# A change to a kernel

A Trainium2 kernel in raw Bass. Each change is traced through the code before it is run; then its result is given, and at the end why.

## The inputs

From the reference program:

~~~python
kernel_name = 'mk_hybrid_d2_jaxref_r8_0e72be'
~~~

The reference program's inputs, by name, type and shape:

~~~text
L0_attn_a_query: float32 [2, 1024, 256]
L0_attn_a_w_q: float32 [256, 2048]
L0_attn_a_b_q: float32 [2048]
L0_attn_a_w_k: float32 [256, 2048]
L0_attn_a_b_k: float32 [2048]
L0_attn_a_w_v: float32 [256, 2048]
L0_attn_a_b_v: float32 [2048]
L0_attn_a_w_o: float32 [2048, 256]
L0_attn_a_b_o: float32 [256]
L0_attn_b_Wk: float32 [256, 256]
L0_attn_b_Wv: float32 [256, 256]
L0_attn_b_Wo: float32 [256, 256]
L0_attn_b_ln_gamma: float32 [256]
L0_attn_b_ln_beta: float32 [256]
L0_ffn_w_gate_up: float32 [2048, 256]
L0_ffn_w_proj: float32 [256, 1024]
L1_attn_a_Wq: float32 [256, 256]
L1_attn_a_Wk: float32 [64, 256]
L1_attn_a_Wv: float32 [64, 256]
L1_attn_a_Wo: float32 [256, 256]
L1_attn_b_Wq: float32 [2048, 256]
L1_attn_b_Wk: float32 [2048, 256]
L1_attn_b_Wv: float32 [2048, 256]
L1_attn_b_Wo: float32 [256, 2048]
L1_ffn_SU_ug: float32 [256]
L1_ffn_SU_dp: float32 [1024]
L1_ffn_Wscale_ug: float32 [2048]
L1_ffn_Wscale_dp: float32 [256]
L1_ffn_W_up: float32 [1024, 256]
L1_ffn_W_gate: float32 [1024, 256]
L1_ffn_W_down: float32 [256, 1024]
~~~

## The kernel

This version passes the check below. Parts that the changes do not touch are left out, as marked.

~~~python
from contextlib import ExitStack
import concourse.bass as bass
from concourse import mybir
F32 = mybir.dt.float32
F32R = mybir.dt.float32r
BF16 = mybir.dt.bfloat16
ALU = mybir.AluOpType
ACT = mybir.ActivationFunctionType
AX = mybir.AxisListType
P = 128
BATCH, SEQ, D = 2, 1024, 256
TOK = BATCH * SEQ
NT = TOK // P
QT = SEQ // P
DC = D // P
LN_EPS = 1e-5
FLT_EPS = 2.0 ** -23
FF = 1024
FC = FF // P
HEADS = 16
DH = 128
BIG = 1e30
RAW = 12 * DH + 2 * D + 6
class Scope:
# ... lines 25 to 31 left out
    def sb(self, name, shape, dt=F32):
        return self.ctx.enter_context(self.nc.sbuf_tensor(f"{self.name}_{name}", shape, dt))
    def ps(self, name, shape, dt=F32):
        return self.ctx.enter_context(self.nc.psum_tensor(f"{self.name}_{name}", shape, dt))
    def sem(self, name):
        self.sems.append(self.nc.alloc_semaphore(f"{self.name}_{name}"))
        return self.sems[-1]
    def clear(self):
        for sem in self.sems:
# ... lines 41 to 45 left out
def layer_norm(nc, name, src, dst, consts, gamma_beta=None):
    split = isinstance(dst, list)
    with Scope(nc, name) as s:
        GT = 4
        NG = NT // GT
# ... lines 51 to 59 left out
        block = s.block()
# ... lines 61 to 88 left out
        def _(act):
            act.wait_ge(mv_done, NT)
            nc.scalar.activation(std[:, :], mv[:, :, 1], ACT.Sqrt, bias=consts["eps"][:, 0:1]).then_inc(std_done, 1)
            for g in range(NG):
                act.wait_ge(turn_done, g + 1)
                for c in range(DC):
# ... lines 95 to 97 left out
                    else:
                        op = nc.scalar.activation(out, turned[g % 2][c][:, :], ACT.Identity,
                                                  scale=gamma_beta[:, c:c + 1],
# ... lines 101 to 103 left out
        def _(pe):
            for g in range(NG):
                if g >= 2:
                    pe.wait_ge(low_done if split else copy_done, (g - 1) * DC)
                pe.wait_ge(xn_done, g * GT + GT)
                for c in range(DC):
                    for j in range(GT):
                        mm = nc.tensor.transpose(turned[g % 2][c][:, j * P:(j + 1) * P],
                                                 xn[g % 2][:, j, c * P:(c + 1) * P], consts["ident"][:, :])
                mm.then_inc(turn_done, 1)
def causal_attention(nc, name, X, consts, pack, cap_dram, slopes=None, out_bias=None, ternary=None):
# ... lines 115 to 122 left out
    with Scope(nc, name) as s:
        raw = s.sb("raw", [P, RAW])
        wqk = [[s.sb(f"wqk{e}{p}", [P, 4 * DH], F32R) for p in "hl"] for e in range(2)]
        wv = [s.sb(f"wv{p}", [P, DC, 2 * DH], F32R) for p in "hl"]
        wo = [[s.sb(f"wo{i}{p}", [P, 2, D], F32R) for p in "hl"] for i in range(2)]
        bqk = [s.sb(f"bqk{i}", [P, 4]) for i in range(2)]
        XT = [s.sb(f"XT{p}", [P, DC, SEQ], F32R) for p in "hl"]
        q = [[s.sb(f"q{i}{p}", [P, SEQ], F32R) for p in "hl"] for i in range(2)]
        k = [[s.sb(f"k{i}{p}", [P, SEQ], F32R) for p in "hl"] for i in range(2)]
        V = [[s.sb(f"V{i}{p}", [P, QT, 2 * DH], F32R) for p in "hl"] for i in range(2)]
# ... lines 133 to 158 left out
        S = [s.ps(f"S{i}", [P, SEQ]) for i in range(2)]
# ... lines 160 to 168 left out
        block = s.block()
        def others(U):
# ... lines 171 to 191 left out
            kind, g = ("pv", "o")[u % 2], (u - 4) // 2 % 4
            at = n if u >= 4 else n - 1
# ... lines 194 to 201 left out
        for U in range(-1, LAST):
# ... lines 203 to 224 left out
        def at(U):
# ... lines 226 to 339 left out
        def _(pe):
            def product(out, lhs, rhs, start=True, stop=True):
                nc.tensor.matmul(out, lhs[H], rhs[H], start=start, stop=False)
                nc.tensor.matmul(out, lhs[H], rhs[L], start=False, stop=False)
                return nc.tensor.matmul(out, lhs[L], rhs[H], start=False, stop=stop)
# ... lines 345 to 357 left out
            def turn(x):
                _, U, a = x
                u = U % QT
                if a == 0:
                    pe.wait_ge(exp_done, U + 1)
                for kt in range(4 * a, min(4 * a + 4, u + 1)):
                    mm = nc.tensor.transpose(bank(x)[:, (kt % 4) * P:(kt % 4 + 1) * P],
                                             prob[u % 4][:, kt * P:(kt + 1) * P], consts["ident"][:, :])
                return mm
            def use(x):
                kind, n, i = x
# ... lines 369 to 432 left out
        def _(act):
# ... lines 434 to 444 left out
            def high(x):
                kind, n, i = x
# ... lines 447 to 467 left out
            def scaled_out(x):
# ... lines 469 to 476 left out
                nc.scalar.activation(part[(i - 1) % 2][:, 1, :], bank(x)[:, D:2 * D], ACT.Copy,
                                     scale=rinv[:, c + 1:c + 2]).then_inc(o_out, 1)
            def exp(U):
# ... lines 480 to 483 left out
                nc.scalar.activation(prob[u % 4][:, 0:end], src[:, 0:end], ACT.Exp, bias=nmin[:, at(U):at(U) + 1],
                                     scale=-1.0, accum_out=rsum[:, at(U):at(U) + 1]).then_inc(exp_done, 1)
# ... lines 486 to 521 left out
        def _(dve):
# ... lines 523 to 532 left out
            def low(x):
                kind, n, i = x
# ... lines 535 to 585 left out
            def smallest(U):
# ... lines 587 to 589 left out
                if alibi:
# ... lines 591 to 595 left out
                    src, add = prob[u % 4][:, 0:end], slope[n % 2][:, 0:end]
                else:
                    src, add = S[u % 2][:, 0:end], cap[:, SEQ - end:SEQ]
# ... lines 599 to 634 left out
def ffn(nc, name, X, consts, w1, w2, rms, weights_in=None, convert=None):
    H, L = 0, 1
    GT = 4
    NG = NT // GT
    N = GT * P
    with Scope(nc, name) as s:
# ... lines 641 to 645 left out
        XT = [[s.sb(f"XT{i}{p}", [P, DC, N], F32R) for p in "hl"] for i in range(2)]
# ... lines 647 to 669 left out
        block = s.block()
        @block.tensor
        def _(pe):
            def product(out, terms, start, stop):
                for x, (lhs, rhs) in enumerate(terms):
                    mm = nc.tensor.matmul(out, lhs, rhs, start=start and x == 0, stop=stop and x == len(terms) - 1)
                return mm
# ... lines 677 to 691 left out
            def project(g, s):
                t, half = divmod(s, 2)
# ... lines 694 to 706 left out
            def turn(g, c):
                pe.wait_ge(xn_done, GT * (g + 1))
                if g:
                    pe.wait_ge(xl_done, DC * (g - 1) + c + 1)
                    if rms and g >= 2 and c == 0:
                        pe.wait_ge(msq_done, g - 1)
                for j in range(GT):
                    mm = nc.tensor.transpose(xp[c][:, j * P:(j + 1) * P], xn[:, j, c * P:(c + 1) * P],
                                             consts["ident"][:, :])
                mm.then_inc(xt_done, 1)
# ... lines 717 to 812 left out
        def _(dve):
# ... lines 814 to 867 left out
            for g in range(NG + 1):
                for f in range(FC):
# ... lines 870 to 885 left out
                    add = scaled_add if rms else plain_add
# ... lines 887 to 891 left out
def hadamard_weights(nc, name, consts, io, w1, w2):
    with Scope(nc, name) as s:
        NCOL = 512
# ... lines 895 to 903 left out
        w_in, dn_in, fold, mixed, done = (s.sem(x) for x in ("w_in", "dn_in", "fold", "mixed", "done"))
        block = s.block()
# ... lines 906 to 908 left out
        def _(sp):
            sp.dma_start(wdn[0][:, :, :], io["dn1"]).then_inc(dn_in, 16)
            sp.dma_start(wug[:, :, :], io["ug1"]).then_inc(w_in, 16)
            sp.dma_start(had[:, :, :], io["had"]).then_inc(w_in, 16)
            sp.dma_start(sc1[:, :], io["sc1"]).then_inc(w_in, 16)
            sp.dma_start(sc2[:, :], io["sc2"]).then_inc(w_in, 16)
            sp.dma_start(su[:, :], io["su"]).then_inc(w_in, 16)
        @block.tensor
        def _(pe):
            pe.wait_ge(w_in, 80)
            for k in range(n1 + n2):
                if k >= 2:
                    pe.wait_ge(done, k - 1)
                if k < n1:
                    ci, n = divmod(k, 2 * FF // NCOL)
# ... lines 924 to 934 left out
        def fold_chunks(pool):
            pool.wait_ge(dn_in, 16)
            for i, h in enumerate((1, 2, 4)):
# ... lines 938 to 941 left out
                nc.gpsimd.tensor_tensor(b[:, :, 0, :], a[:, :, 0, :], a[:, :, 1, :], ALU.add).then_inc(fold, 1)
                nc.gpsimd.tensor_tensor(b[:, :, 1, :], a[:, :, 0, :], a[:, :, 1, :], ALU.subtract).then_inc(fold, 1)
        @block.vector
        def _(dve):
            dve.wait_ge(w_in, 80)
            for k in range(n1 + n2):
# ... lines 948 to 951 left out
                if k < n1:
                    ci, n = divmod(k, 2 * FF // NCOL)
                    nc.vector.scalar_tensor_tensor(out[:, :], acc[k % 2][:, :], su[:, ci:ci + 1],
                                                   sc1[:, n * NCOL:(n + 1) * NCOL],
                                                   ALU.mult, ALU.mult).then_inc(done, 1)
                else:
                    c = 2 * (k - n1)
                    nc.vector.scalar_tensor_tensor(out[:, 0:D], acc[k % 2][:, 0:D], su[:, DC + c:DC + c + 1],
                                                   sc2[:, :], ALU.mult, ALU.mult).then_inc(half_done, 1)
                    nc.vector.scalar_tensor_tensor(out[:, D:2 * D], acc[k % 2][:, D:2 * D],
                                                   su[:, DC + c + 1:DC + c + 2], sc2[:, :],
                                                   ALU.mult, ALU.mult).then_inc(done, 1)
        def place(parts1, parts2, k):
            if k < n1:
                ci, n = divmod(k, 2 * FF // NCOL)
# ... lines 967 to 970 left out
        def _(act):
            for k in range(n1 + n2):
                act.wait_ge(done, k + 1)
                nc.scalar.activation(place(w1[0], w2[0], k), full[k % 2][:, :], ACT.Copy).then_inc(high_done, 1)
        @block.gpsimd
        def _(pool):
            fold_chunks(pool)
            for k in range(n1 + n2):
                pool.wait_ge(high_done, k + 1)
                nc.gpsimd.tensor_tensor(place(w1[1], w2[1], k), full[k % 2][:, :],
                                        place(w1[0], w2[0], k).bitcast(F32), ALU.subtract).then_inc(low_done, 1)
def rotary_features(nc, name, XT, jobs, table):
    with Scope(nc, name) as s:
        N = 512
# ... lines 985 to 992 left out
        w_in, pe_done, mul_done, add_done = (s.sem(x) for x in ("w_in", "pe", "mul", "add"))
        block = s.block()
        work = [(k, m, n) for k, job in enumerate(jobs) for m in range(job[3]) for n in range(TOK // N)]
        @block.sync
        def _(sp):
            sp.dma_start(cs[:, :, :], table).then_inc(w_in, 16)
            for k, job in enumerate(jobs):
                sp.dma_start(w_sb[k][:, :, :, :], job[1]).then_inc(w_in, 16)
        @block.tensor
        def _(pe):
            pe.wait_ge(w_in, 16 * (1 + len(jobs)))
            for i, (k, m, n) in enumerate(work):
                M = jobs[k][2]
                if i >= 2:
                    pe.wait_ge(mul_done, 2 * (i - 1))
                for v, bank in enumerate((pa, pb)):
                    for c in range(DC):
                        mm = nc.tensor.matmul(bank[i % 2][0:M, :], w_sb[k][:, v, c, m * M:(m + 1) * M],
                                              XT[:, c, n * N:(n + 1) * N], start=(c == 0), stop=(c == DC - 1))
                mm.then_inc(pe_done, 1)
        @block.vector
        def _(dve):
            dve.wait_ge(w_in, 16 * (1 + len(jobs)))
            for i, (k, m, n) in enumerate(work):
                M, pos = jobs[k][2], n * N % SEQ
                dve.wait_ge(pe_done, i + 1)
                if i >= 2:
                    dve.wait_ge(add_done, i - 1)
                nc.vector.tensor_tensor(ta[i % 2][0:M, :], pa[i % 2][0:M, :], cs[0:M, 0, pos:pos + N],
                                        ALU.mult).then_inc(mul_done, 1)
                nc.vector.tensor_tensor(tb[i % 2][0:M, :], pb[i % 2][0:M, :], cs[0:M, 1, pos:pos + N],
                                        ALU.mult).then_inc(mul_done, 1)
        @block.gpsimd
        def _(pool):
            for i, (k, m, n) in enumerate(work):
                dst, M = jobs[k][0], jobs[k][2]
                pool.wait_ge(mul_done, 2 * (i + 1))
                nc.gpsimd.tensor_tensor(dst[0:M, m, n * N:(n + 1) * N], ta[i % 2][0:M, :], tb[i % 2][0:M, :],
                                        ALU.add).then_inc(add_done, 1)
def project_tokens(nc, name, XT, w_dram, width, put):
    with Scope(nc, name) as s:
        w = s.sb("w", [P, DC, width])
        acc = [s.ps(f"acc{i}", [P, width]) for i in range(4)]
        w_in, pe_done, out_done = s.sem("w_in"), s.sem("pe"), s.sem("out")
        block = s.block()
        @block.sync
        def _(sp):
            sp.dma_start(w[:, :, :], w_dram).then_inc(w_in, 16)
        @block.tensor
        def _(pe):
            pe.wait_ge(w_in, 16)
            for t in range(NT):
                if t >= 4:
                    pe.wait_ge(out_done, t - 3)
                for c in range(DC):
                    mm = nc.tensor.matmul(acc[t % 4][:, :], XT[:, c, t * P:(t + 1) * P], w[:, c, :],
                                          start=(c == 0), stop=(c == DC - 1))
                mm.then_inc(pe_done, 1)
        @block.vector
        def _(dve):
            for t in range(NT):
                dve.wait_ge(pe_done, t + 1)
                put(t, acc[t % 4]).then_inc(out_done, 1)
def turn(nc, name, src, dst, consts, to_features):
    with Scope(nc, name) as s:
        bank = [s.ps(f"bank{i}", [P, 4 * P]) for i in range(4)]
        pe_done, out_done = s.sem("pe"), s.sem("out")
        block = s.block()
# ... lines 1061 to 1066 left out
        def _(pe):
            for i, (c, g) in enumerate(work):
                if i >= 4:
                    pe.wait_ge(out_done, i - 3)
                for j in range(4):
                    t = 4 * g + j
                    mm = nc.tensor.transpose(bank[i % 4][:, j * P:(j + 1) * P],
                                             tok(src, c, t) if to_features else feat(src, c, t), consts["ident"][:, :])
                mm.then_inc(pe_done, 1)
        @block.scalar
        def _(act):
            for i, (c, g) in enumerate(work):
                act.wait_ge(pe_done, i + 1)
                if to_features:
                    out = dst[:, c, g * 4 * P:(g + 1) * 4 * P]
                    nc.scalar.activation(out, bank[i % 4][:, :], ACT.Copy).then_inc(out_done, 1)
                else:
                    nc.scalar.activation(dst(c, g), bank[i % 4][:, :].rearrange("p (t n) -> p t n", n=P),
                                         ACT.Copy).then_inc(out_done, 1)
TERMS = [(0, 3), (1, 2), (2, 1)]
NROW = 48
def grouped_attention(nc, name, X, XT, consts, io):
    NKV, NQ, HD = 8, 4, 8
    NUNIT = BATCH * NKV
    scale = HD ** -0.5
    qs = nc.dram_tensor(f"{name}_qs", (3, NKV, HD, TOK // 512, NQ, 512), BF16, kind="Internal").ap()
    ks = nc.dram_tensor(f"{name}_ks", (3, NKV // 4, HD, 4, TOK), BF16, kind="Internal").ap()
    with Scope(nc, name) as o:
        AO = o.sb("AO", [P, NT, D])
        Vx = o.sb("Vx", [P, NT, NKV, 32])
        with Scope(nc, name + "p") as p:
# ... lines 1098 to 1100 left out
            with Scope(nc, name + "z") as z:
                zd = z.sem("zd")
                block = z.block()
                @block.gpsimd
                def _(pool):
                    nc.gpsimd.memset(Vx[:, :, :, HD:32], 0.0).then_inc(zd, 1)
                    pool.wait_ge(zd, 1)
                    nc.gpsimd.memset(Vx[:, :, :, HD:HD + 1], 1.0).then_inc(zd, 1)
# ... lines 1109 to 1111 left out
            with Scope(nc, name + "s") as s:
                N = 2048
                rem = [s.sb(f"rem{i}", [P, N]) for i in range(3)]
                part = [s.sb(f"part{i}", [P, 3, N], BF16) for i in range(3)]
                cast_done, rem_done, stored = s.sem("cast"), s.sem("rem"), s.sem("stored")
# ... lines 1117 to 1119 left out
                def _(act):
                    for k in range(3):
                        for i, (src, m, M) in enumerate(work):
                            if k:
                                act.wait_ge(rem_done, 3 * (k - 1) + i + 1)
                            x = rem[i][0:M, :] if k else src[0:M, m, :]
                            nc.scalar.activation(part[i][0:M, k, :], x, ACT.Copy).then_inc(cast_done, 1)
                @block.vector
                def _(dve):
                    for k in range(2):
                        for i, (src, m, M) in enumerate(work):
                            dve.wait_ge(cast_done, 3 * k + i + 1)
                            x = rem[i][0:M, :] if k else src[0:M, m, :]
                            nc.vector.tensor_tensor(rem[i][0:M, :], x, part[i][0:M, k, :],
                                                    ALU.subtract).then_inc(rem_done, 1)
                @block.sync
                def _(sp):
                    for k in range(3):
                        for i, (src, m, M) in enumerate(work):
                            sp.wait_ge(cast_done, 3 * k + i + 1)
                            if i == 2:
                                sp.dma_start(ks[k], part[i][0:M, k, :]).then_inc(stored, 16)
                                continue
                            for t in range(TOK // 512):
                                sp.dma_start(qs[k, 4 * m:4 * m + 4, :, t], part[i][:, k, t * 512:(t + 1) * 512]
                                             ).then_inc(stored, 16)
                    sp.wait_ge(stored, 16 * (3 + 3 * 2 * (TOK // 512)))
        with Scope(nc, name + "m") as s:
# ... lines 1148 to 1152 left out
            ROWS, SLOTS = 64, 3
            Q = [s.sb(f"Q{i}", [P, 2, NQ, 512], BF16) for i in range(SLOTS)]
            K = [s.sb(f"K{i}", [P, SEQ], BF16) for i in range(SLOTS)]
# ... lines 1156 to 1163 left out
            Eb = s.ps("E", [P, 3, 512])
# ... lines 1165 to 1168 left out
            s_done, e_done, pv_done, o_out = s.sem("s_done"), s.sem("e_done"), s.sem("pv_done"), s.sem("o_out")
# ... lines 1170 to 1179 left out
            for h in range(NH):
                for half in range(2 * QT):
                    at = (10, 11, 12, 13)[half] if half < 4 else 2 * half + 7
# ... lines 1183 to 1193 left out
            def _(pool):
                for i in range(SLOTS):
                    for g in range(2):
                        pool.dma_start(K[i][g * ROWS + NROW:g * ROWS + NROW + 3, :], io["krows"]).then_inc(ones_in, 16)
                def load(n):
                    b, kv = divmod(n, NKV)
                    cols = slice(b * SEQ, (b + 1) * SEQ)
                    for g in range(2):
                        at = g * ROWS
                        for q, w in TERMS:
                            rows = slice(at, at + w * HD)
                            pool.dma_start(K[n % SLOTS][rows, :], ks[0:w, kv // 4, :, kv % 4, cols]
                                           ).then_inc(q_in[n % SLOTS], 16)
                            pool.dma_start(Q[n % SLOTS][rows, :, :, :],
                                           qs[q:q + 1, kv, :, 2 * b:2 * b + 2].rearrange("o d t s n -> o d (t s n)")
                                           .broadcast_to([w, HD, 2 * NQ * 512])).then_inc(q_in[n % SLOTS], 16)
                            at += w * HD
                def split(h):
# ... lines 1212 to 1216 left out
                    nc.gpsimd.tensor_tensor(mrem[:, 0, :], mT[:, :], mpart[:, 0, :],
                                            ALU.subtract).then_inc(split_done, 1)
# ... lines 1219 to 1221 left out
                    nc.gpsimd.tensor_tensor(mrem[:, 1, :], mrem[:, 0, :], mpart[:, 1, :],
                                            ALU.subtract).then_inc(split_done, 1)
# ... lines 1224 to 1234 left out
            def _(sp):
                for h in range(NH):
                    n, _, _, qh = place(h)
                    for x in range(3):
                        sp.wait_ge(split_done, 5 * h + 2 * x + 1)
                        for g in range(2):
                            row = g * ROWS + NROW + x
                            sp.dma_start(Q[n % SLOTS][row:row + 1, qh, 2 * g:2 * g + 2, :]
                                         .rearrange("o s (t n) -> o (s t) n", n=P),
                                         mpart[8 * g:8 * g + 8, x, :]).then_inc(max_in, 16)
            @block.tensor
            def _(pe):
                def item(x):
                    kind, h, r = x
# ... lines 1249 to 1253 left out
                    if kind == "row":
                        slot, q0 = r // 4, r % 4 * P
                        if qh == 0 and r == 0:
                            pe.wait_ge(q_in[n % SLOTS], 16 * 12 * (n // SLOTS + 1))
                        for x in range(2):
                            at = x * ROWS
# ... lines 1260 to 1265 left out
                        mm = nc.tensor.transpose(out[0:4 * NQ, 0:P], nm[h % 2][:, :], consts["ident"][:, :])
# ... lines 1267 to 1272 left out
                def key_scores(g):
                    if g >= 2:
                        pe.wait_ge(e_done, g - 1)
                    for e in range(*groups[g]):
# ... lines 1277 to 1281 left out
                        rows = slice(j % 2 * ROWS, j % 2 * ROWS + NROW + 3)
# ... lines 1283 to 1285 left out
                def values(h, kt, half):
# ... lines 1287 to 1291 left out
                    if half == 0:
                        pe.wait_ge(e_done, group_of[k * NQ + NQ - 1] + 1)
                    for j in range(NQ):
                        mm = nc.tensor.matmul(Ob[32 * j:32 * j + 32, cols], Vx[:, b * QT + kt, kv, :],
                                              pr[:, (k * NQ + j) % NR, cols],
                                              start=(kt == 0 and half == 0), stop=(kt == QT - 1),
                                              skip_group_check=True)
# ... lines 1299 to 1308 left out
            def _(act):
                def copy_o(h):
# ... lines 1311 to 1313 left out
                    nc.scalar.activation(Ot[:, :], Ob[:, :], ACT.Copy).then_inc(o_out, 1)
                copied = 0
                for g, (a, b) in enumerate(groups):
# ... lines 1317 to 1320 left out
                    nc.scalar.activation(pr[:, a % NR:a % NR + b - a, :].rearrange("p a n -> p (a n)"),
                                         Eb[:, a % 3:a % 3 + b - a, :].rearrange("p a n -> p (a n)"),
                                         ACT.Exp, scale=scale).then_inc(e_done, 1)
# ... lines 1324 to 1328 left out
            def _(dve):
                for x in items:
                    kind, h, r = x
# ... lines 1332 to 1334 left out
                    dve.wait_ge(m_done, i + 1)
                    if kind == "row":
                        nc.vector.tensor_reduce(nm[h % 2][:, r:r + 1], src[:, :], AX.X, ALU.max,
                                                negate=True).then_inc(m_read, 1)
                    elif kind == "max":
                        if h >= 1:
                            dve.wait_ge(split_done, 5 * h)
                        nc.vector.tensor_copy(mT[:, :], src[0:4 * NQ, 0:P]).then_inc(turned_out, 1)
                        dve.wait_ge(turned_out, h + 1)
                        dve.sem_inc(m_read, 1)
                    else:
                        heads = src[:, 0:512].rearrange("p (q j e) -> p q j e", q=4, j=NQ)
                        if h >= 1:
                            dve.wait_ge(m_read, no["out", h - 1, 0] + 1)
                        nc.vector.reciprocal(rinv[:, :, :], heads[:, :, :, HD]).then_inc(ri_done, 1)
                        dve.wait_ge(ri_done, h + 1)
                        t0 = b * QT + qh * 4
                        out = AO[:, t0:t0 + 4, kv * NQ * HD:(kv + 1) * NQ * HD]
                        nc.vector.tensor_tensor(out.rearrange("p q (j d) -> p q j d", d=HD), heads[:, :, :, 0:HD],
                                                rinv[:, :, :].unsqueeze(3).broadcast_to([P, 4, NQ, HD]),
                                                ALU.mult).then_inc(m_read, 1)
        turn(nc, name + "t", AO, XT, consts, True)
        project_tokens(nc, name + "o", XT, io["wo1"], D, lambda t, ps: nc.vector.tensor_tensor(
# ... lines 1358 to 1510 stand in the diff
def keep_weights(nc, scope, name, kept, tiles):
    kept_done = scope.sem("kept")
    with Scope(nc, name) as s:
        block = s.block()
        @block.sync
        def _(sp):
            for dst, tile in zip(kept, tiles):
                sp.dma_start(dst, tile.rearrange("p c n -> p (c n)").bitcast(F32)).then_inc(kept_done, 16)
    return kept_done
def settle(nc, scope, name, sem, value):
    with Scope(nc, name) as s:
        block = s.block()
        @block.sync
        def _(sp):
            sp.wait_ge(sem, value)
    scope.clear()
def fetch_weights(nc, scope, name, kept, tiles):
    back_in = scope.sem("back_in")
    with Scope(nc, name) as s:
        block = s.block()
        @block.sync
        def _(sp):
            for src, tile in zip(kept, tiles):
                sp.dma_start(tile.rearrange("p c n -> p (c n)").bitcast(F32), src).then_inc(back_in, 16)
    scope.ctx.callback(scope.clear)
    return back_in
def program(nc, io, out):
    with Scope(nc, "all") as s:
        X = s.sb("X", [P, NT, D])
        ident = s.sb("ident", [P, P])
# ... lines 1541 to 1544 left out
        minus_half = s.sb("minus_half", [P, NT])
        consts = {"gamma_beta": gamma_beta, "ident": ident, "eps": eps, "ones": ones, "group": group,
                  "minus_half": minus_half}
        with Scope(nc, "load") as l:
# ... lines 1549 to 1551 left out
            def _(sp):
                sp.dma_start(X[:, :, :], io["x"]).then_inc(x_in, 16)
                sp.dma_start(ident[:, :], io["ident"]).then_inc(x_in, 16)
                sp.dma_start(group[:, :], io["group"]).then_inc(x_in, 16)
                sp.dma_start(gamma_beta[:, :], io["gamma_beta"]).then_inc(x_in, 16)
                sp.wait_ge(x_in, 64)
            @block.gpsimd
            def _(pool):
                nc.gpsimd.memset(eps[:, 0:1], LN_EPS).then_inc(made, 1)
                nc.gpsimd.memset(eps[:, 1:2], FLT_EPS).then_inc(made, 1)
                nc.gpsimd.memset(ones[:, :], 1.0).then_inc(made, 1)
                nc.gpsimd.memset(minus_half[:, :], -0.5).then_inc(made, 1)
        def parts(scope, name, shape):
            return [scope.sb(name + p, shape, F32R) for p in "hl"]
        with Scope(nc, "tern") as t:
# ... lines 1567 to 1575 left out
            with Scope(nc, "s3") as o:
                XT = o.sb("XT", [P, DC, TOK])
# ... lines 1578 to 1580 left out
        with Scope(nc, "s5") as o:
            XT = o.sb("XT", [P, DC, TOK])
            layer_norm(nc, "ln5", X, XT, consts)
            grouped_attention(nc, "ga5", X, XT, consts, io)
        kept = [nc.dram_tensor(f"kept{i}", (P, n), F32, kind="Internal").ap()
                for i, n in enumerate((DC * 2 * FF, DC * 2 * FF, FC * D, FC * D))]
# ... lines 1587 to 1603 left out
            def _(sp):
                sp.dma_start(out, X[:, :, :]).then_inc(saved, 16)
                sp.wait_ge(saved, 16)
def kernel(**inputs):
# ... lines 1608 to 1611 left out
    np = _np
# ... lines 1613 to 1631 left out
    arrays = {
        "x": np.ascontiguousarray(a["L0_attn_a_query"].reshape(NT, P, D).transpose(1, 0, 2)),
        "ident": np.eye(P, dtype=f32),
        "cap0": np.concatenate([np.zeros((P, SEQ - P), f32), np.where(key > query, 1e10, 0.0).astype(f32)], axis=1),
        "cap1": np.concatenate([np.full((P, SEQ - P), -1024.0, f32),
                                np.where(key > query, BIG, -1024.0).astype(f32)], axis=1),
        "slopes": -slopes[:, None] * np.arange(SEQ, dtype=f32)[None, :],
# ... lines 1639 to 1641 left out
        "bo": np.ascontiguousarray(np.broadcast_to(a["L0_attn_a_b_o"], (P, D))),
        "gu0": np.ascontiguousarray(chunks(a["L0_ffn_w_gate_up"].T).reshape(P, -1)),
        "pr0": np.ascontiguousarray(chunks(a["L0_ffn_w_proj"].T).reshape(P, -1)),
    }
    import ml_dtypes as _ml
    bf16 = _ml.bfloat16
    arrays["group"] = np.where(key // 64 == query // 64, 1.0 / 64, 0.0).astype(bf16)
    def rope(width):
        inv = (1.0 / f32(10000.0) ** (np.arange(width // 2, dtype=f32) / f32(width // 2))).astype(f32)
        ang = np.arange(SEQ, dtype=f32)[None, :] * inv[np.arange(P) % (width // 2)][:, None]
        sign = np.where(np.arange(P) % width < width // 2, -1.0, 1.0).astype(f32)[:, None]
        return np.ascontiguousarray(np.stack([np.cos(ang), np.sin(ang) * sign], axis=1).astype(f32))
    spread = np.arange(P) // 4 % 8
    q_order = np.arange(256).reshape(8, 2, 2, 8).transpose(0, 3, 2, 1).ravel()
    k_order = np.arange(64).reshape(2, 4, 8).transpose(0, 2, 1).ravel()
    def rotary(w, width, order=slice(None)):
        wt = w.T
        swapped = wt.reshape(D, -1, 2, width // 2)[:, :, ::-1, :].reshape(D, -1)[:, order]
        wt = wt[:, order]
        return np.ascontiguousarray(np.stack([chunks(wt), chunks(swapped)], axis=1))
    h = np.array([[1]], f32)
    while len(h) < P:
        h = np.block([[h, h], [h, -h]]).astype(f32)
    same = key // 16 == query // 16
    arrays.update({
        "gamma_beta": np.ascontiguousarray(np.concatenate(
            [a["L0_attn_b_ln_gamma"].reshape(DC, P).T, a["L0_attn_b_ln_beta"].reshape(DC, P).T], axis=1)),
# ... lines 1669 to 1676 stand in the diff
        "wo1": np.ascontiguousarray(chunks(a["L1_attn_a_Wo"].T)),
        "krows": np.ones((3, SEQ), bf16),
        "had": np.ascontiguousarray(np.stack([h / 16, -h / 16, h / 32, h / 32], axis=1).astype(f32)),
        "ug1": np.ascontiguousarray(np.concatenate([chunks(a["L1_ffn_W_gate"].T), chunks(a["L1_ffn_W_up"].T)], axis=2)),
        "dn1": np.ascontiguousarray(chunks(a["L1_ffn_W_down"].T)),
        "sc1": np.ascontiguousarray(np.broadcast_to(
            np.concatenate([a["L1_ffn_Wscale_ug"][FF:], a["L1_ffn_Wscale_ug"][:FF]]), (P, 2 * FF))),
        "sc2": np.ascontiguousarray(np.broadcast_to(a["L1_ffn_Wscale_dp"], (P, D))),
        "su": np.ascontiguousarray(np.concatenate(
            [a["L1_ffn_SU_ug"].reshape(DC, P).T, a["L1_ffn_SU_dp"].reshape(FC, P).T], axis=1)),
        "pack1": pack(a["L1_attn_b_Wq"].T, a["L1_attn_b_Wk"].T, a["L1_attn_b_Wv"].T, a["L1_attn_b_Wo"].T,
                      zeros, zeros, zeros),
    })
    nc = _bacc.Bacc("TRN2", target_bir_lowering=False, num_devices=1)
    io = {k: nc.dram_tensor(f"in_{k}", v.shape, _mybir.dt.from_np(v.dtype), kind="ExternalInput").ap()
          for k, v in arrays.items()}
    out = nc.dram_tensor("out_0", (P, NT, D), F32, kind="ExternalOutput").ap()
    program(nc, io, out)
    r = _run(nc, [{f"in_{k}": v for k, v in arrays.items()}], core_ids=[0])
    y = r.results[0]["out_0"]
    return np.ascontiguousarray(y.transpose(1, 0, 2)).reshape(BATCH, SEQ, D)
~~~

## The check

Each version is built for the chip and then run in the instruction-level simulator with its race detector on. The run must end, and the outputs must be finite and agree with the reference within bounds. A version can fail by a data race, a semaphore race, a deadlock, NaN or inf, wrong values, a read of memory that it has not written, or a refusal by the build. The simulator fills memory that was never written with NaN and refuses most reads of bytes that still belong to an earlier tile.

## Change 1, to the kernel above

~~~diff
--- before.py
+++ after.py
@@ -1358,153 +1358,173 @@
             X[:, t, :], ps[:, :], X[:, t, :], ALU.add))
 def delta_rule(nc, name, X, XT, consts, io):
     C = 16
-    NC = P // C
+    B = 2 * C
+    NB = SEQ // B
+    NS = SEQ // C
     NCH = BATCH * DC
+    GB = 4
+    NG = NB // GB
+    QB = 8
     with Scope(nc, name) as o:
+        Zt = o.sb("Zt", [P, NT, D])
         kT = o.sb("kT", [P, DC, TOK])
-        KV = o.sb("KV", [P, NT, DC, 2, P])
         rotary_features(nc, name + "r", XT, [(kT, io["wk0"], P, 2)], io["rope0"])
-        project_tokens(nc, name + "v", XT, io["wv0"], D, lambda t, ps: nc.vector.tensor_copy(
-            KV[:, t, :, 1, :], ps[:, :].rearrange("p (c n) -> p c n", n=P)))
-        turn(nc, name + "k", kT, lambda c, g: KV[:, 4 * g:4 * g + 4, c, 0, :], consts, False)
+        zd = nc.dram_tensor(f"{name}_zd", (BATCH, NB, 2, C, D), F32, kind="Internal").ap()
         with Scope(nc, name + "m") as s:
-            masks = s.sb("masks", [P, NC])
-            hm = s.sb("hm", [P, 2, P])
-            MK = [s.sb(f"MK{i}", [P, NC, P]) for i in range(2)]
-            AB = [[s.sb(f"AB{i}{q}", [P, NC, 2, P]) for q in range(NCH)] for i in range(2)]
-            W = [[s.sb(f"W{q}{i}", [P, P]) for i in range(2)] for q in range(NCH)]
-            WB = [s.sb(f"WB{q}", [P, P]) for q in range(NCH)]
-            U = [s.ps(f"U{q}", [P, 4 * P]) for q in range(NCH)]
-            Z = [s.ps(f"Z{i}", [P, NCH, P]) for i in range(2)]
-            PP = [s.ps(f"PP{i}", [P, 2, 2, P]) for i in range(2)]
-            m_in = s.sem("m_in")
-            mk_done = s.sem("mk_done")
-            pp_done = s.sem("pp_done")
-            ab_done = s.sem("ab_done")
-            w_done = s.sem("w_done")
-            wb_done = s.sem("wb_done")
-            u_done = s.sem("u_done")
-            z_done = s.sem("z_done")
-            z_out = s.sem("z_out")
+            wv = s.sb("wv", [P, DC, D])
+            half = s.sb("half", [P, 2])
+            hm = s.sb("hm", [P, P])
+            V = s.sb("V", [P, NB, P])
+            K = [s.sb(f"K{i}", [P, NB, P]) for i in range(2)]
+            Zc = [s.sb(f"Zc{i}", [P, NB, P]) for i in range(2)]
+            E = s.sb("E", [P, P])
+            W = [s.sb(f"W{b}", [P, DC, P]) for b in range(BATCH)]
+            Wp = [s.ps(f"Wp{b}", [P, DC, 512]) for b in range(BATCH)]
+            Zp = [s.ps(f"Zp{i}", [P, 512]) for i in range(2)]
+            VB, KB = s.ps("VB", [P, GB * P]), s.ps("KB", [P, GB * P])
+            w_in, m_in = s.sem("w_in"), s.sem("m_in")
+            vb_full, kb_full = s.sem("vb_full"), s.sem("kb_full")
+            v_done, k_done = s.sem("v_done"), s.sem("k_done")
+            z_done, e_done, u_done, w_done, z_out = (
+                [s.sem(f"{x}{b}") for b in range(BATCH)] for x in ("z_done", "e_done", "u_done", "w_done", "z_out"))
+            stored, zt_in = s.sem("stored"), s.sem("zt_in")
             block = s.block()
-            NS = NC * NCH
-            NP = NCH * NC // 2
-            PC = NC // 2
+            def rows(b, c):
+                return slice(B * (DC * b + c), B * (DC * b + c) + B)
+            def half_rows(b):
+                return slice(B * DC * b, B * DC * (b + 1))
+            def store(eng, b, k):
+                eng.wait_ge(z_out[b], 2 * QB * (k + 1))
+                for c in range(DC):
+                    for par in range(2):
+                        at = B * (DC * b + c) + C * par
+                        eng.dma_start(zd[b, k * QB:(k + 1) * QB, par, :, c * P:(c + 1) * P].rearrange("r k n -> k r n"),
+                                      Zc[par][at:at + C, k * QB:(k + 1) * QB, :]).then_inc(stored, 16)
             @block.sync
             def _(sp):
-                sp.dma_start(masks[:, :], io["chunk"]).then_inc(m_in, 16)
-                sp.dma_start(hm[:, :, :], io["hm"]).then_inc(m_in, 16)
+                sp.dma_start(hm[:, :], io["hm"]).then_inc(m_in, 16)
+                sp.dma_start(half[:, :], io["half"]).then_inc(m_in, 16)
+                sp.dma_start(wv[:, :, :], io["wv0"]).then_inc(w_in, 16)
+                for k in range(NB // QB):
+                    store(sp, 0, k)
+                    sp.wait_ge(stored, 16 * 2 * DC * BATCH * (k + 1))
+                    for b in range(BATCH):
+                        t = b * QT + k * QB * B // P
+                        n = QB * B // P
+                        sp.dma_start(Zt[:, t:t + n, :],
+                                     zd[b, k * QB:(k + 1) * QB].rearrange("(t r) h k n -> (r h k) t n", t=n)
+                                     ).then_inc(zt_in, 16)
+                sp.wait_ge(zt_in, 16 * BATCH * (NB // QB))
+            @block.gpsimd
+            def _(pool):
+                for k in range(NB // QB):
+                    store(pool, 1, k)
+            @block.tensor
+            def _(pe):
+                def tokens(b, blk):
+                    return slice(b * SEQ + blk * B, b * SEQ + (blk + 1) * B)
+                def build_k(n, j):
+                    if n >= 1 and j == 0:
+                        pe.wait_ge(k_done, 2 * n)
+                    for b in range(BATCH):
+                        for c in range(DC):
+                            mm = nc.tensor.matmul(KB[rows(b, c), j * P:(j + 1) * P],
+                                                  kT[:, c, tokens(b, GB * n + j)], consts["ident"][:, :],
+                                                  start=True, stop=True)
+                    if j == GB - 1:
+                        mm.then_inc(kb_full, 1)
+                def build_v(n, j):
+                    if n >= 1 and j == 0:
+                        pe.wait_ge(v_done, n)
+                    for ci in range(DC):
+                        for b in range(BATCH):
+                            for c in range(DC):
+                                mm = nc.tensor.matmul(VB[rows(b, c), j * P:(j + 1) * P],
+                                                      XT[:, ci, tokens(b, GB * n + j)], wv[:, ci, c * P:(c + 1) * P],
+                                                      start=(ci == 0), stop=(ci == DC - 1), skip_group_check=True)
+                    if j == GB - 1:
+                        mm.then_inc(vb_full, 1)
+                for b in range(BATCH):
+                    for c in range(DC):
+                        mm = nc.tensor.matmul(Wp[b][:, c, 0:P], consts["ident"][:, :], consts["ident"][:, :],
+                                              start=True, stop=True)
+                    mm.then_inc(u_done[b], 1)
+                pe.wait_ge(w_in, 16)
+                for j in range(GB):
+                    build_k(0, j)
+                    build_v(0, j)
+                for t in range(NS):
+                    blk, par = divmod(t, 2)
+                    for b in range(BATCH):
+                        pe.wait_ge(w_done[b], t + 1)
+                        if t >= 2:
+                            pe.wait_ge(z_out[b], t - 1)
+                        for c in range(DC):
+                            mm = nc.tensor.matmul(Zp[t % 2][rows(b, c), 0:P], kT[:, c, tokens(b, blk)], W[b][:, c, :],
+                                                  start=True, stop=True, skip_group_check=True)
+                        mm.then_inc(z_done[b], 1)
+                    n, at = divmod(t, 2 * GB)
+                    if n + 1 < NG:
+                        if at < GB:
+                            build_k(n + 1, at)
+                        else:
+                            build_v(n + 1, at - GB)
+                    if t == NS - 1:
+                        continue
+                    for b in range(BATCH):
+                        pe.wait_ge(e_done[b], t + 1)
+                        if t % (2 * GB) == 0:
+                            pe.wait_ge(k_done, 2 * n + 2)
+                        for c in range(DC):
+                            mm = nc.tensor.matmul(Wp[b][:, c, 0:P], K[par][rows(b, c), blk, :], E[rows(b, c), :],
+                                                  start=False, stop=True, skip_group_check=True)
+                        mm.then_inc(u_done[b], 1)
             @block.scalar
             def _(act):
-                act.sem_inc(z_out, 2)
+                def copy_k(n):
+                    act.wait_ge(kb_full, n + 1)
+                    for par in range(2):
+                        nc.scalar.activation(K[par][:, GB * n:GB * (n + 1), :].rearrange("p g n -> p (g n)"), KB[:, :],
+                                             ACT.Copy, scale=half[:, par:par + 1]).then_inc(k_done, 1)
+                def copy_v(n):
+                    act.wait_ge(vb_full, n + 1)
+                    nc.scalar.activation(V[:, GB * n:GB * (n + 1), :].rearrange("p g n -> p (g n)"), VB[:, :],
+                                         ACT.Copy).then_inc(v_done, 1)
                 act.wait_ge(m_in, 32)
-                def mask_k(t, q):
-                    b, c = divmod(q, DC)
-                    if not (isinstance(t, int) and t == 0 and q < 2):
-                        act.wait_ge(pp_done, t * NP + PC * (q - 1))
-                    for j in range(NC):
-                        nc.scalar.activation(MK[q % 2][:, j, :],
-                                             KV[:, bass.ds(t + b * QT, 1), c, 0, :].rearrange("p a n -> p (a n)"),
-                                             ACT.Copy, scale=masks[:, j:j + 1]).then_inc(mk_done, 1)
-                def copy_z(t, slot):
-                    act.wait_ge(z_done, t + 1)
+                copy_k(0)
+                copy_v(0)
+                for t in range(NS):
+                    blk, par = divmod(t, 2)
                     for b in range(BATCH):
-                        op = nc.scalar.activation(XT[:, :, bass.ds(t * P + b * SEQ, P)],
-                                                  Z[slot][:, b * DC:(b + 1) * DC, :], ACT.Copy)
-                    op.then_inc(z_out, 1)
-                for q in range(NCH):
-                    mask_k(0, q)
-                with act.Fori(0, QT // 2 - 1) as i:
-                    for slot in range(2):
-                        for q in range(NCH):
-                            mask_k(i * 2 + (slot + 1), q)
-                        copy_z(i * 2 + slot, slot)
-                for q in range(NCH):
-                    mask_k(QT - 1, q)
-                copy_z(QT - 2, 0)
-                copy_z(QT - 1, 1)
-            @block.gpsimd
-            def _(pool):
-                def tile(t, slot):
-                    pool.wait_ge(ab_done, t * NP + NP)
-                    for j in range(NC):
-                        for q in range(NCH):
-                            pool.wait_ge(w_done, t * NS + (j * NCH + q + 1))
-                            nc.gpsimd.tensor_tensor(WB[q][:, :], W[q][j % 2][:, :], AB[slot][q][:, j, 1, :],
-                                                    ALU.add).then_inc(wb_done, 1)
-                with pool.Fori(0, QT // 2) as i:
-                    for slot in range(2):
-                        tile(i * 2 + slot, slot)
-            @block.tensor
-            def _(pe):
-                def product(t, p):
-                    q, pair = divmod(p, PC)
-                    b, c = divmod(q, DC)
-                    pe.wait_ge(mk_done, t * (NCH * NC) + (q * NC + 2 * pair + 2))
-                    if not (isinstance(t, int) and t == 0 and p < 2):
-                        pe.wait_ge(ab_done, t * NP + (p - 1))
-                    for e in range(2):
-                        mm = nc.tensor.matmul(PP[p % 2][:, e, :, :], MK[q % 2][:, 2 * pair + e, :],
-                                              KV[:, bass.ds(t + b * QT, 1), c, :, :].rearrange("p a v n -> p (a v n)"),
-                                              start=True, stop=True)
-                    mm.then_inc(pp_done, 1)
-                def tile(t, slot, following):
-                    pe.wait_ge(z_out, t + 1)
-                    pe.wait_ge(ab_done, t * NP + NP)
-                    for j in range(NC):
-                        for q in range(NCH):
-                            b, c = divmod(q, DC)
-                            pe.wait_ge(w_done, t * NS + (j * NCH + q + 1))
-                            z = nc.tensor.matmul(Z[slot][:, q, j * C:(j + 1) * C], W[q][j % 2][:, :],
-                                                 kT[:, c, bass.ds(t * P + (b * SEQ + j * C), C)],
-                                                 start=True, stop=True)
-                            if j == NC - 1 and q == NCH - 1:
-                                z.then_inc(z_done, 1)
-                            nc.tensor.matmul(U[q][:, 0:P], AB[slot][q][:, j, 0, :], W[q][j % 2][:, :],
-                                             start=True, stop=True).then_inc(u_done, 1)
-                        if following:
-                            product(t + 1, 2 * j)
-                            product(t + 1, 2 * j + 1)
-                for p in range(NP):
-                    product(0, p)
-                with pe.Fori(0, QT // 2 - 1) as i:
-                    for slot in range(2):
-                        tile(i * 2 + slot, slot, True)
-                tile(QT - 2, 0, True)
-                tile(QT - 1, 1, False)
+                        act.wait_ge(z_done[b], t + 1)
+                        nc.scalar.activation(Zc[par][half_rows(b), blk, :], Zp[t % 2][half_rows(b), 0:P],
+                                             ACT.Copy).then_inc(z_out[b], 1)
+                    n, at = divmod(t, 2 * GB)
+                    if n + 1 < NG:
+                        if at == GB - 1:
+                            copy_k(n + 1)
+                        if at == 2 * GB - 1:
+                            copy_v(n + 1)
             @block.vector
             def _(dve):
+                def masked(b, t):
+                    dve.wait_ge(u_done[b], t + 1)
+                    nc.vector.tensor_tensor(W[b][:, :, :], Wp[b][:, :, 0:P],
+                                            hm[:, :].unsqueeze(1).broadcast_to([P, DC, P]),
+                                            ALU.mult).then_inc(w_done[b], 1)
                 dve.wait_ge(m_in, 32)
-                for q in range(NCH):
-                    nc.vector.tensor_copy(W[q][0][:, :], consts["ident"][:, :]).then_inc(w_done, 1)
-                def masked(t, slot, p):
-                    q, pair = divmod(p, PC)
-                    dve.wait_ge(pp_done, t * NP + (p + 1))
-                    nc.vector.tensor_tensor(AB[slot][q][:, 2 * pair:2 * pair + 2, :, :].rearrange("p j v n -> p j (v n)"),
-                                            PP[p % 2][:, :, :, :].rearrange("p j v n -> p j (v n)"),
-                                            hm[:, :, :].rearrange("p v n -> p (v n)").unsqueeze(1)
-                                            .broadcast_to([P, 2, 2 * P]),
-                                            ALU.mult).then_inc(ab_done, 1)
-                def tile(t, slot, following):
-                    for j in range(NC):
-                        for q in range(NCH):
-                            dve.wait_ge(u_done, t * NS + (j * NCH + q + 1))
-                            dve.wait_ge(wb_done, t * NS + (j * NCH + q + 1))
-                            nc.vector.tensor_tensor(W[q][(j + 1) % 2][:, :], U[q][:, 0:P], WB[q][:, :],
-                                                    ALU.add).then_inc(w_done, 1)
-                        if following:
-                            masked(t + 1, 1 - slot, 2 * j)
-                            masked(t + 1, 1 - slot, 2 * j + 1)
-                for p in range(NP):
-                    masked(0, 0, p)
-                with dve.Fori(0, QT // 2 - 1) as i:
-                    for slot in range(2):
-                        tile(i * 2 + slot, slot, True)
-                tile(QT - 2, 0, True)
-                tile(QT - 1, 1, False)
-    with Scope(nc, name + "n") as o:
-        Zt = o.sb("Zt", [P, NT, D])
-        turn(nc, name + "z", XT, lambda c, g: Zt[:, 4 * g:4 * g + 4, c * P:(c + 1) * P], consts, False)
+                for b in range(BATCH):
+                    masked(b, 0)
+                for t in range(NS - 1):
+                    blk = t // 2
+                    if t % (2 * GB) == 0:
+                        dve.wait_ge(v_done, t // (2 * GB) + 1)
+                    for b in range(BATCH):
+                        dve.wait_ge(z_done[b], t + 1)
+                        nc.vector.tensor_tensor(E[half_rows(b), :], V[half_rows(b), blk, :],
+                                                Zp[t % 2][half_rows(b), 0:P], ALU.subtract).then_inc(e_done[b], 1)
+                    for b in range(BATCH):
+                        masked(b, t + 1)
         layer_norm(nc, name + "l", Zt, XT, consts, consts["gamma_beta"])
     project_tokens(nc, name + "o", XT, io["wo0"], D, lambda t, ps: nc.vector.tensor_tensor(
         X[:, t, :], ps[:, :], X[:, t, :], ALU.add))
@@ -1669,8 +1689,8 @@
         "rope0": rope(16), "wk0": rotary(a["L0_attn_b_Wk"], 16),
         "wv0": np.ascontiguousarray(chunks(a["L0_attn_b_Wv"].T)),
         "wo0": np.ascontiguousarray(chunks(a["L0_attn_b_Wo"].T)),
-        "chunk": (np.arange(P)[:, None] // 16 == np.arange(8)[None, :]).astype(f32),
-        "hm": np.ascontiguousarray(np.stack([same * f32(-2.0 / 256), same * f32(2.0 / 256)], axis=1).astype(f32)),
+        "half": (np.arange(P)[:, None] % 32 // 16 == np.arange(2)[None, :]).astype(f32) * f32(2.0 / 256),
+        "hm": same.astype(f32),
         "rope1": rope(8)[spread], "wq1": rotary(a["L1_attn_a_Wq"], 8, q_order),
         "wk1": rotary(a["L1_attn_a_Wk"], 8, k_order),
         "wv1": np.ascontiguousarray(chunks(a["L1_attn_a_Wv"].T)),
~~~

### Trace

1. The hunks in order.
 - Constants: NB=32 blocks of 32 tokens, NS=64 steps, NG=8 groups, QB=8.
 - `KV` goes. `Zt` moves into the outer scope, and DRAM `zd` is new.
 - `V`, `K`, `Zc`, `E`, `W`, `Wp`, `Zp`, `VB` and `KB` replace the old tiles.
 - Semaphores: per-batch `z_done`, `e_done`, `u_done`, `w_done`, `z_out`, plus shared `stored` and `zt_in`.
 - SP and Pool store `Zc` to `zd`, and SP loads `Zt` back.
 - PE, ACT and DVE bodies are unrolled over t.
 - The final `turn` goes.
 - Inputs: `half` is new and replaces `chunk`, and `hm` becomes [P, P].

2. PSUM space. `Wp` is 2 tensors of [P,2,512] fp32, so 4 banks. `Zp` takes 2, `VB` 1 and `KB` 1, for 8 in all. The rotary scope has closed by then. The large visible SBUF tiles are X 16, XT 16, kT 16, Zt 16, V 16, K 32 and Zc 32 KiB. The removed KV and AB alone were 96 KiB, so space holds.

3. Arithmetic. The old step was W += (2/256)k^T(v - kW), masked per head. The new step computes `Zp` = kW with masked W and E = V - Zp. It then adds K[par]^T E into unmasked `Wp`, and `masked` multiplies by the 0/1 `hm`. `half` is (p%32//16==par)*2/256, so K[par] has zeros on the other 16 tokens. E is finite there, so no NaN enters. The starting value is ident times ident. The formula agrees.

4. Accumulation bits. The first `Wp[b][:, c, 0:P]` matmul has start=True, and later ones have start=False. c=0 and c=1 sit in separate banks, so neither start clears the other. This also keeps row tiles 32*(2b+c) in separate banks; the Trainium skill's PSUM page says that different row tiles cannot access the same bank at the same time. For `VB`, each (b,c) owns a quadrant. ci=0 clears and ci=1 adds, with no other start in that quadrant between them. Closed.

5. Operands. `Zp` matmul: lhsT [128,32], rhs [128,128], out 32 partitions at 0/32/64/96. `Wp` matmul: lhsT [32,128], rhs [32,128], both at the same start partition. DVE's E takes one PSUM input and one SBUF input, both on half_rows(b). All are legal.

6. W and `Wp`. At t=0, u_done[b]=1 lets masked(b,0) run, and w_done becomes 1. PE makes Zp, and z_done is 1. DVE writes E, and e_done is 1. PE adds into `Wp`, and u_done is 2. masked(b,1) waits for 2 and overwrites W after the matmuls that read it. At t=31, PE waits w_done>=32, which masked(b,31) supplies. At t=62, u_done becomes 64, masked(b,63) gives w_done 64, and PE at t=63 takes it. No cycle.

7. E has one buffer. DVE's write at t+1 waits z_done[b]>=t+2. PE issues that matmul after the `Wp` matmuls of t for both batches, and matmuls complete in order. Closed by `dve.wait_ge(z_done[b], t + 1)`.

8. `Zp` slot reuse. At t=2, PE waits z_out[b]>=1, the ACT copy of t=0. DVE's read of t=0 ended before e_done[b]>=1, which PE has already waited on. At t=63 the wait is 62. Bytes are safe.

9. `Zp` bank sharing. Both ACT's copy and DVE's subtract wait only on z_done[b]>=t+1, then read the same bank and quadrants. The Trainium skill's PSUM page counts a ScalarE read against a VectorE read in one bank × quadrant as a collision. This is a real hardware hazard with no closing line. The bytes do not conflict, since both are reads, and whether the check's detector counts it is not shown by the code. PE writing the b=1 quadrants while b=0 is read touches other quadrants, which that page allows.

10. K and V groups. build_k(0,3) gives kb_full=1, and copy_k(0) gives k_done=2. build_k(1,0) at t=0 waits 2. build_k(1,3) runs at t=3, and ACT's copy_k(1) follows its t=3 copies. PE at t=8 waits k_done>=4. build_v(1,0) at t=4 waits v_done>=1, copy_v(1) runs at t=7, and DVE at t=8 waits v_done>=2. In the last group n=7, n+1<NG stops both. Closed.

11. Store contents. Zc[par] rows at 32*(2b+c)+16*par, 16 partitions by 8 blocks, go to zd[b, 8k:8k+8, par, :, c]. The wait is z_out[b]>=16(k+1), and the last is 64. The load groups r (stride 32 rows), h (16 rows) and k (1 row) into 128 contiguous rows, with t=2 tiles at b*8+2k. Shapes and order agree.

12. The shared semaphore. SP at k issues four stores (b=0) into `stored`. Pool at k issues four (b=1) into the same `stored`. SP then waits 128(k+1): 128, 256, 384, 512. What keeps Pool's k=1 increments out of SP's wait for 128? Pool's only wait is `eng.wait_ge(z_out[b], 2 * QB * (k + 1))`, so z_out[1]>=32 for k=1. z_out comes from ACT, which depends on PE and DVE. Nothing in that chain waits for `stored` or for SP's stores, because Zc is not reused. Pool k=0 gives 64 and Pool k=1 gives 64 more, making 128 with none of SP's four stores landed. SP's load of zd[0, 0:8] would then read unwritten DRAM. The same holds if only some DMAs lag.

13. Can time close step 12? Pool's k=1 comes 16 steps after k=0, so an ordinary run probably lands SP's stores first. Time is not an order, though. The DMA page says DMAs from different queues interleave on the 16 engines unordered, and it warns against two in-flight DMAs sharing a semaphore. The wait at 128 can be met by different sets of increments, and Pool's k=1 increments are unordered with it. The waits at 256 and 384 share the fault. Only 512 is a total.

14. `zt_in` is incremented by SP loads only and is waited on once at its total of 128 (16*2*4). The final `stored` wait at 512 covers Pool's DMAs before the scope clears. XT is untouched until `layer_norm` writes it. Closed.

15. Weighing. Values, space, operands and progress hold. Two places stay open: the concurrent ACT/DVE read of a `Zp` bank, and `stored`, fed by two queues that run ahead of each other and waited on at intermediate totals. The second is an unordered increment against a wait on every schedule, so a detector that follows semaphore order should name it. The first is met earlier but is read against read. The forecast is a semaphore race on `stored`.

Verdict before the run: it fails with a semaphore race (chance of passing: 30 in 100).

### Result

The version failed with a data race.

~~~text
PsumBankConflict: PSUM bank conflict (core 0): DVE READ(dr3m_Zp0) and the earlier Activation READ(dr3m_Zp0) both use PSUM bank 4, partitions 0-31, and nothing orders them: the earlier instruction is Activation instruction #1446 and engine DVE is only synchronized with Activation instructions through #1445.
Prior Instruction I-17740 : ACT Activation wait:S[dr3m_z_done0]>=1 out=[dt.float32@dr3m_Zc0_set:[[4096, 64], [1, 128]]] in=[dt.float32@dr3m_Zp0_set:[[512, 64], [1, 128]], 0, 1, 0] func=ActivationFunctionType.Copy  update:S[dr3m_z_out0]++1
Current Instruction I-18039 : DVE TensorTensor wait:S[dr3m_z_done0]>=1 out=[dt.float32@dr3m_E_set:[[128, 64], [1, 128]]] in=[dt.float32@dr3m_V_set:[[4096, 64], [1, 128]], dt.float32@dr3m_Zp0_set:[[512, 64], [1, 128]]] op=AluOpType.subtract  update:S[dr3m_e_done0]++1
~~~

## Trying a fix

Step 9 found it: Activation #1446 copies `dr3m_Zp0`, DVE subtracts from bank 4, partitions 0-31; both wait only for `z_done0` 1. The copy must follow the subtraction, leaving the recurrence untouched. Step 12's `stored` slip is mended too: per-batch counts, with earlier stores landed before new ones.

~~~diff
--- before.py
+++ after.py
@@ -1388,5 +1388,6 @@
             z_done, e_done, u_done, w_done, z_out = (
                 [s.sem(f"{x}{b}") for b in range(BATCH)] for x in ("z_done", "e_done", "u_done", "w_done", "z_out"))
-            stored, zt_in = s.sem("stored"), s.sem("zt_in")
+            stored = [s.sem(f"stored{b}") for b in range(BATCH)]
+            zt_in = s.sem("zt_in")
             block = s.block()
             def rows(b, c):
@@ -1395,4 +1396,6 @@
                 return slice(B * DC * b, B * DC * (b + 1))
             def store(eng, b, k):
+                if k:
+                    eng.wait_ge(stored[b], 16 * 2 * DC * k)
                 eng.wait_ge(z_out[b], 2 * QB * (k + 1))
                 for c in range(DC):
@@ -1400,5 +1403,5 @@
                         at = B * (DC * b + c) + C * par
                         eng.dma_start(zd[b, k * QB:(k + 1) * QB, par, :, c * P:(c + 1) * P].rearrange("r k n -> k r n"),
-                                      Zc[par][at:at + C, k * QB:(k + 1) * QB, :]).then_inc(stored, 16)
+                                      Zc[par][at:at + C, k * QB:(k + 1) * QB, :]).then_inc(stored[b], 16)
             @block.sync
             def _(sp):
@@ -1408,5 +1411,6 @@
                 for k in range(NB // QB):
                     store(sp, 0, k)
-                    sp.wait_ge(stored, 16 * 2 * DC * BATCH * (k + 1))
+                    for b in range(BATCH):
+                        sp.wait_ge(stored[b], 16 * 2 * DC * (k + 1))
                     for b in range(BATCH):
                         t = b * QT + k * QB * B // P
@@ -1498,4 +1502,5 @@
                     for b in range(BATCH):
                         act.wait_ge(z_done[b], t + 1)
+                        act.wait_ge(e_done[b], min(t + 1, NS - 1))
                         nc.scalar.activation(Zc[par][half_rows(b), blk, :], Zp[t % 2][half_rows(b), 0:P],
                                              ACT.Copy).then_inc(z_out[b], 1)
~~~

Each copy now follows its subtraction; step 63 has none, so its count stays at 63. The subtraction needs only earlier copies, so no cycle forms. Each store semaphore climbs by 64 per round, and the next round starts after those 64 have landed, which orders its increments after the counted ones. One more semaphore is needed. The remaining risk is numerical or in the strided DMA views; a pass is likely. Chance of passing: 84 in 100.

The patched version passed the check.

The run confirms that the patched version passes; it was not run on a chip. No run tested the semaphore hunks alone, so the `stored` mend is argued, not proven. "both wait only for `z_done0` 1" is false for DVE: at t=0 it also runs `dve.wait_ge(v_done, t // (2 * GB) + 1)`. That wait orders DVE after `copy_v(0)`, but not against the copy of `Zp` that ACT issues next. The patch cures the conflict, giving up the overlap of copy and subtraction; Pool's next store round now waits for its last.

## Why change 1 failed

The deciding rule is that two engines may not use one PSUM bank × quadrant unordered, even for two reads. The Trainium skill's PSUM page states it and the message enforces it. In the original kernel `Z` was read only by ACT, and `U` and `PP` only by DVE.

A chip would be harmed where the reads overlap: that page measured ScalarE read against VectorE read as `PSUM_COLLISION`, status 1004, mostly with wrong data.

The trace in hindsight. Step 9 found the exact pair and said no line closes it, then left its weight open: "whether the check's detector counts it is not shown by the code". The text of the check does not mention PSUM banks, so that doubt was fair. Step 9's words "wait only on z_done[b]>=t+1" miss DVE's `v_done` wait in every eighth step, t=0 included. That wait does not order the pair, so its finding stands. The step that misled the forecast is step 15, which discounted the pair as "read against read". It noted itself that this pair is met earlier: it stands at t=0, while the `stored` wait needs 16 steps of `z_out`. With the pair counted as a hazard, the forecast would have been a data race.

The `stored` fault of steps 12 and 13 holds by the code, but no run shows whether the checker would report it, because the one failing run stopped earlier. The patched version does not have it. Each b has its own semaphore, and a queue's next round of stores is issued only after its earlier rounds have landed, so those increments are ordered after the ones that SP's wait counted.

To carry over. When a change makes two of TensorE, ScalarE and VectorE access one PSUM bank × quadrant, reads included, check that semaphores order the two accesses. Waiting for the same count releases both accesses and does not order one before the other.
